# A change to a kernel

A Trainium2 kernel in raw Bass for eight cores. Each change is traced through the code before it is run; then its result is given, and at the end why.

## The inputs

From the reference program:

~~~python
kernel_name = 'mk_prb_d2_jaxref_1024_593dd6'
~~~

The reference program's inputs, by name, type and shape, before any split over the cores:

~~~text
L0_attn_x: float32 [8, 2048, 1024]
L0_attn_conv_w: float32 [1024, 1, 4]
L0_attn_conv_b: float32 [1024]
L0_attn_in_proj_w: float32 [320, 1024]
L0_attn_in_proj_b: float32 [320]
L0_attn_A_log: float32 [64]
L0_attn_out_proj_w: float32 [1024, 64]
L0_attn_out_proj_b: float32 [1024]
L0_ffn_gate_w: float32 [8, 1024]
L0_ffn_gate_bias: float32 [8]
L0_ffn_w1: float32 [8, 1024, 1024]
L0_ffn_w3: float32 [8, 1024, 1024]
L0_ffn_w2: float32 [8, 1024, 1024]
L0_ffn_sw1: float32 [2048, 1024]
L0_ffn_sw3: float32 [2048, 1024]
L0_ffn_sw2: float32 [1024, 2048]
L1_attn_Wq: float32 [1024, 1024]
L1_attn_Wk: float32 [1024, 1024]
L1_attn_Wv: float32 [1024, 1024]
L1_attn_Wo: float32 [1024, 1024]
L1_ffn_router_w: float32 [8, 1024]
L1_ffn_w1: float32 [8, 4096, 1024]
L1_ffn_b1: float32 [8, 4096]
L1_ffn_w2: float32 [8, 1024, 4096]
L1_ffn_b2: float32 [8, 1024]
~~~

## The kernel

This version passes the check below. Parts that the changes do not touch are left out, as marked.

~~~python
import numpy as np
from contextlib import ExitStack
import concourse.bass as bass
import concourse.mybir as mybir
from concourse.bass_utils import run_bass_kernel_spmd
F32 = mybir.dt.float32
BF16 = mybir.dt.bfloat16
I32 = mybir.dt.int32
AF = mybir.ActivationFunctionType
ALU = mybir.AluOpType
AX = mybir.AxisListType
D = 1024
T = 2048
KT = D // 128
NTT = T // 128
CW = 512
NCH = T // CW
# ... lines 18 to 20 left out
NPAIR = D // 128
NBLK = T // 64
F1 = 4 * D
NT = 23
NA = 2 * NT
CHK = 4096
L0ROWS = 6 * 128
# ... lines 28 to 32 left out
def build():
    nc = bass.Bass("TRN2", target_bir_lowering=False)
    def din(name, shape):
        return nc.dram_tensor(name, shape, F32, kind="ExternalInput").ap()
    def scratch(name, shape, dt):
        return nc.dram_tensor(name, shape, dt).ap()
    d_x = din("x", [T, D])
    d_y = nc.dram_tensor("y", [T, D], F32, kind="ExternalOutput").ap()
# ... lines 41 to 49 left out
    d_sh = din("shared", [2 * L0ROWS, CHK])
    d_w0 = din("l0w", [NE * L0ROWS, CHK])
    d_w1 = din("l1w", [NE * L1ROWS, CHK])
# ... lines 53 to 55 left out
    d_wo = din("wo", [128, KT * D])
    d_xn0 = scratch("s_xn0", [T, D], BF16)
    d_xm = scratch("s_xm", [T, D], F32)
    d_y0 = scratch("s_y0", [NT * 256, D], F32)
    d_x1 = scratch("s_x1", [T, D], F32)
    d_xn1 = scratch("s_xn1", [T, D], BF16)
    d_q = scratch("s_q", [D, T], BF16)
    d_k = scratch("s_k", [D, T], BF16)
    d_v = scratch("s_v", [T, D], BF16)
# ... lines 65 to 67 left out
    d_ot = scratch("s_ot", [D, T], BF16)
    with ExitStack() as top:
        et = top.enter_context
        def sem(name):
            return et(nc.semaphore(name))
# ... lines 73 to 77 left out
        def tsb(ctx, name, w, dt=F32, p=128):
            return ctx.enter_context(nc.sbuf_tensor(name, [p, w], dt))
# ... lines 80 to 99 left out
        wA = tsb(top, "wA", 8 * CHK, BF16)
        yb = wA[0:DS + 1, 6 * CHK:6 * CHK + T]
        outpw = wA[0:DS + 1, 6 * CHK + T:6 * CHK + T + D]
        w_row0 = sem("w_row0")
        w_row1 = sem("w_row1")
        tok0 = sem("tok0")
        tok1 = sem("tok1")
# ... lines 107 to 112 stand in the diff
            return g.indirect_dma_start(
                out=dst, out_offset=None, in_=table,
                in_offset=bass.IndirectOffsetOnAxis(ap=idx, axis=0),
                element_offset=off, bounds_check=bound, oob_is_err=False)
        def router_tables(ctx, rt):
# ... lines 118 to 124 left out
            r["tl"] = tsb(ctx, f"{rt}_tl", NE)
# ... lines 126 to 145 left out
        def per_tok1(ts, c0=0, w=NTT):
            return bass.AP(ts, c0, [[w, 128], [1, NTT], [1, 1]])
        def over_tok(ts):
            return bass.AP(ts, 0, [[NE, 128], [0, NTT], [1, NE]])
        def route_dve(v, l, r, n):
# ... lines 151 to 230 left out
                v.tensor_reduce(bass.AP(r["tl"], 0, [[NE, 128], [1, NE], [1, 1]]),
                                bass.AP(r["cnt"], 0, [[NE * NE, 128], [NE, NE], [1, NE]]),
                                axis=AX.X, op=ALU.add)
# ... lines 234 to 258 left out
            if n == 11:
# ... lines 260 to 272 left out
                v.scalar_tensor_tensor(r["sm"][:], r["et"][:], float(L1ROWS if l else L0ROWS), r["sm"][:],
# ... lines 274 to 280 left out
            if 12 <= n < 20:
# ... lines 282 to 284 left out
                for i in range(4):
# ... lines 286 to 288 left out
                    c0 = i * 2 * NA
                    v.tensor_scalar(r["oha"][q % 2][:, c0:c0 + NA], coli[:, 0:NA],
                                    r["abf"][:, j:j + 1], rowi[:, 0:1], ALU.is_equal, ALU.mult)
                    v.tensor_scalar(r["oha"][q % 2][:, c0 + NA:c0 + 2 * NA], coli[:, 0:NA],
# ... lines 293 to 318 left out
        def chunk_copy(g, dst, src, done):
            g.dma_start(out=dst, in_=src).then_inc(done, 16)
        TP = T + 4
# ... lines 322 to 325 left out
        def ln0_stage():
            with ExitStack() as ctx:
# ... lines 328 to 341 left out
                zr = tsb(ctx, "zr", T, F32, DS)
                br = tsb(ctx, "br", T, F32, DS)
                cr = tsb(ctx, "cr", T, F32, DS)
# ... lines 345 to 356 left out
                normed = lsem("n0_normed")
# ... lines 358 to 373 left out
                def _(s):
                    def store(q):
                        s.wait_ge(normed, q + 1)
                        s.dma_start(out=d_xn0[q * 128:(q + 1) * 128, :], in_=xnr[q % 3][:]).then_inc(xn_st[q % 3], 16)
                    for tt in range(NTT):
                        if tt >= 4:
                            s.wait_ge(normed, tt - 3)
# ... lines 381 to 393 left out
                def _(g):
# ... lines 395 to 402 left out
                    def part(ts, w, c0, a):
                        return bass.AP(ts, c0, [[KT * w, 128], [w, KT], [1, a]])
# ... lines 405 to 410 left out
                    g.drain()
                    g.tensor_copy(gwb[:], gw[:])
                    for j in range(DCONV):
                        g.tensor_tensor(bass.AP(gwt, j * KT * 3 * DS, [[DCONV * KT * 3 * DS, 128], [3 * DS, KT], [1, 3 * DS]]),
# ... lines 415 to 420 stand in the diff
                def _(t):
                    def logits(q):
                        t.wait_ge(evicted, q + 1)
                        for k in range(KT):
                            t.matmul(bank(7, 384 + q * NE, 384 + (q + 1) * NE), xcol(k, q * 128, (q + 1) * 128),
                                     gatew[:, k * NE:(k + 1) * NE], start=(k == 0), stop=(k == KT - 1))
                    def project(c):
# ... lines 428 to 438 left out
                        n = CW - 1 if c == NCH - 1 else CW
# ... lines 440 to 451 left out
                    for tt in range(NTT):
                        t.wait_ge(normed, tt + 1)
# ... lines 454 to 464 left out
                    project(NCH - 1)
                @blk.scalar
                def _(s):
# ... lines 468 to 490 left out
                    def soft(c):
                        if c == 0:
                            s.wait_ge(bias_r, 1)
                        if c == NCH - 1:
# ... lines 495 to 511 left out
                    proj_out(NCH - 1)
# ... lines 513 to 518 left out
                def _(v):
# ... lines 520 to 540 left out
                    def norm(tt):
# ... lines 542 to 549 left out
                        v.drain().then_inc(normed, 1)
# ... lines 551 to 585 left out
                    for c in range(NCH):
                        b = c % 2
                        cols = slice(c * CW, (c + 1) * CW)
                        if c == 2:
                            proj_out(3)
                            v.wait_ge(pev_a, NCH)
                            for dst, q in ((zr, 9), (br, 10), (cr, 11)):
                                v.tensor_scalar(dst[:, T - 1:T], sm[:, q:q + 1], -1.0, None, ALU.mult)
                            v.drain().then_inc(last_r, 1)
                        v.wait_ge(pev_a, c + 1)
                        v.tensor_scalar(t2[b][:], zr[:, cols], sm[:, 6:7], 0.0, ALU.add, ALU.max)
# ... lines 597 to 612 left out
                        v.scalar_tensor_tensor(t6[b][:], br[:, cols], sm[:, 7:8], t6[b][:], ALU.add, ALU.mult)
# ... lines 614 to 616 left out
                        v.drain()
                        v.scalar_tensor_tensor(yb[0:DS, cols], cr[:, cols], sm[:, 8:9], hs[b][:], ALU.add, ALU.mult)
                        v.drain().then_inc(state, 1)
        def w_up(w, which, fm, k):
# ... lines 621 to 627 stand in the diff
                  16: 12, 17: 13, 18: 14, 19: 15, 20: 16, 21: 17, 22: 18, 23: 19, 26: 20}
        def shared0_stage(wB, hs, xg):
            with ExitStack() as ctx:
                r = router_tables(ctx, "r0")
# ... lines 632 to 637 left out
                dn_mm = lsem("s0_dn")
                y_fr = lsem("s0_yfr")
# ... lines 640 to 644 left out
                def _(g):
                    last_w = g.to_reg(NE * L0ROWS - 1)
                    last_t = g.to_reg(T - 1)
                    g.wait_ge(w_row0, 1)
                    for j in range(6):
                        gather(g, wB[:, j * CHK:(j + 1) * CHK], d_w0, wrow_i[0][:, 0:1], last_w,
                               j * 128 * CHK).then_inc(wb_ld[j], 16)
# ... lines 652 to 670 left out
                def _(t):
                    g = d = 0
                    for kind, c in SH_ORDER:
                        if kind == "up":
                            for fm in range(KT):
# ... lines 676 to 678 left out
                                if c == 0:
                                    t.wait_ge(wa_ld[fm // 2], 16)
                                for which in range(2):
                                    for k in range(KT):
                                        mm = t.matmul(bank(2 * which + g % 2), w_up(wA, which, fm, k),
# ... lines 684 to 690 left out
                        else:
                            t.wait_ge(hdone, c + 1)
                            for j in (4, 5):
                                t.wait_ge(wa_ld[j], 16)
                            for tl in range(4):
                                for n in range(2):
                                    if d >= 3:
                                        t.wait_ge(y_fr, d - 2)
                                    for fm in range(KT):
                                        t.matmul(bank(4 + d % 3), hs[c % 2][:, fm * CW + tl * 128:fm * CW + (tl + 1) * 128],
                                                 w_dn(wA, fm, n), start=(fm == 0), stop=False)
                                    t.matmul(bank(4 + d % 3), yb[:, c * CW + tl * 128:c * CW + (tl + 1) * 128],
                                             outpw[:, n * CW:(n + 1) * CW], start=False, stop=True).then_inc(dn_mm, 1)
                                    d += 1
                @blk.scalar
                def _(s):
                    s.preload_act_table(AF.Silu)
                    for g in range(KT * NCH):
# ... lines 709 to 717 left out
                def _(v):
                    g = d = 0
                    for kind, c in SH_ORDER:
                        if kind == "up":
                            if c >= 2:
                                v.wait_ge(dn_mm, 8 * (c - 1))
# ... lines 724 to 731 left out
                        else:
                            for tl in range(4):
                                q = 4 * c + tl
                                v.wait_ge(a_ld[q % 3], 16 * (q // 3 + 1))
                                for n in range(2):
                                    v.wait_ge(dn_mm, d + 1)
                                    cols = slice(n * CW, (n + 1) * CW)
                                    v.tensor_add(acc[q % 3][:, cols], acc[q % 3][:, cols], bank(4 + d % 3)).then_inc(y_fr, 1)
                                    d += 1
                                v.drain().then_inc(row, 1)
        def routed0_stage(wB, hs, xg):
            with ExitStack() as ctx:
# ... lines 744 to 750 left out
                dn_mm = lsem("e0_dn")
                y_fr = lsem("e0_yfr")
                turned = lsem("e0_turned")
                xgt_cp = lsem("e0_xgtcp")
                y_st = [lsem(f"e0_yst{i}") for i in range(4)]
                blk = ctx.enter_context(nc.Block("routed0", no_gpsimd_drain=True))
                @blk.gpsimd
                def _(g):
                    last_w = g.to_reg(NE * L0ROWS - 1)
                    last_t = g.to_reg(T - 1)
                    for i in range(1, NT):
                        if i >= 2:
                            g.wait_ge(turned, 2 * (i - 1))
                        for tl in range(2):
                            gather(g, xg[i % 2][tl][:], d_xn0, tok_i[0][:, 2 * i + tl:2 * i + tl + 1],
                                   last_t).then_inc(xg_ld[i % 2], 16)
# ... lines 767 to 784 stand in the diff
                @blk.tensor
                def _(t):
                    def turn(i):
                        t.wait_ge(xg_ld[i % 2], 32 * (i // 2 + 1))
# ... lines 789 to 797 left out
                    for i in range(NT):
                        t.wait_ge(xgt_cp, 2 * (i + 1))
                        for j in range(4):
                            u = 4 * i + j
                            t.wait_ge(wb_ld[j], 16 * (i + 1))
# ... lines 803 to 809 left out
                                                      w_up(wB, which, 2 * j + f, k),
                                                      xgt[i % 2][:, k * 256:(k + 1) * 256],
                                                      start=(k == 0), stop=(k == KT - 1))
                            mm.then_inc(up_mm, 1)
# ... lines 814 to 823 stand in the diff
                                    mm = t.matmul(bank(4 + d % 2), hs[i % 2][:, fm * 256 + tl * 128:fm * 256 + (tl + 1) * 128],
                                                  w_dn(wB, fm, n), start=(fm == 0), stop=(fm == KT - 1))
                                mm.then_inc(dn_mm, 1)
                                d += 1
# ... lines 828 to 846 left out
                def _(v):
                    d = 0
                    for i in range(NT):
                        for j in range(4):
                            u = 4 * i + j
# ... lines 852 to 862 stand in the diff
                                d += 1
        def shared1_stage(wB, hs):
            with ExitStack() as ctx:
                silu = [tsb(ctx, f"s1_silu{i}", CW, BF16) for i in range(2)]
# ... lines 867 to 877 left out
                dn_mm = lsem("s1_dn")
                y_fr = lsem("s1_yfr")
# ... lines 880 to 882 left out
                normed = lsem("s1_normed")
# ... lines 884 to 891 left out
                def _(g):
                    last_y = g.to_reg(NT * 256 - 1)
                    for q in range(NTT):
# ... lines 895 to 898 left out
                        if 1 <= q <= 3:
                            w = KT * D
                            chunk_copy(g, wB[:, (q - 1) * w:q * w], d_wqkv[:, (q - 1) * w:q * w], s_wqkv[q - 1])
                @blk.sync
                def _(s):
                    def store(q):
                        s.wait_ge(var, q + 1)
                        s.dma_start(out=d_x1[q * 128:(q + 1) * 128, :], in_=acc[q % 4][:]).then_inc(a_st[q % 4], 16)
                        s.wait_ge(normed, q + 1)
                        s.dma_start(out=d_xn1[q * 128:(q + 1) * 128, :], in_=xnr[q % 3][:]).then_inc(n_st[q % 3], 16)
                    for q in range(NTT):
                        if q >= 4:
                            s.wait_ge(a_st[q % 4], 16 * (q // 4))
                            s.wait_ge(normed, q - 3)
# ... lines 913 to 922 left out
                def _(t):
# ... lines 924 to 928 left out
                    def turn(q):
                        if q:
                            logits(q - 1)
                        t.wait_ge(normed, q + 1)
# ... lines 933 to 936 left out
                    for kind, c in SH_ORDER:
                        if kind == "up":
                            for fm in range(KT):
# ... lines 940 to 942 left out
                                if c == 0:
                                    t.wait_ge(wa_ld[fm // 2], 32)
                                for which in range(2):
                                    for k in range(KT):
                                        mm = t.matmul(bank(2 * which + g % 2), w_up(wA, which, fm, k),
# ... lines 948 to 950 left out
                        else:
                            t.wait_ge(hdone, c + 1)
                            for j in (4, 5):
                                t.wait_ge(wa_ld[j], 32)
                            for tl in range(4):
                                for n in range(2):
                                    if d >= 2:
                                        t.wait_ge(y_fr, d - 1)
                                    for fm in range(KT):
                                        mm = t.matmul(bank(4 + d % 2), hs[c % 2][:, fm * CW + tl * 128:fm * CW + (tl + 1) * 128],
                                                      w_dn(wA, fm, n), start=(fm == 0), stop=(fm == KT - 1))
                                    mm.then_inc(dn_mm, 1)
# ... lines 963 to 998 left out
                def _(v):
                    def norm(q):
# ... lines 1001 to 1008 left out
                        v.drain().then_inc(normed, 1)
                    g = d = 0
                    for kind, c in SH_ORDER:
                        if kind == "up":
                            if c >= 2:
                                v.wait_ge(dn_mm, 8 * (c - 1))
# ... lines 1015 to 1020 left out
                        else:
                            for q in range(4 * c, 4 * c + 4):
                                a = acc[q % 4]
                                v.wait_ge(a_ld[q % 4], 16 * (q // 4 + 1))
                                for n in range(2):
                                    v.wait_ge(dn_mm, d + 1)
                                    cols = slice(n * CW, (n + 1) * CW)
                                    v.tensor_add(a[:, cols], a[:, cols], bank(4 + d % 2)).then_inc(y_fr, 1)
# ... lines 1029 to 1044 left out
        def qkv_stage(wB):
            with ExitStack() as ctx:
                r = router_tables(ctx, "r1")
                stg = [tsb(ctx, f"qk_stg{i}", T, BF16) for i in range(3)]
# ... lines 1049 to 1053 left out
                NG = 2 * NPAIR + NTT // 2
                W = KT * D
                @blk.gpsimd
                def _(g):
                    last_w = g.to_reg(NE * L1ROWS - 1)
                    g.wait_ge(w_row1, 1)
                    for j in range(8):
                        gather(g, wA[:, j * CHK:(j + 1) * CHK], d_w1, wrow_i[1][:, 0:1], last_w,
                               j * 128 * CHK).then_inc(wa_ld[j], 16)
                    g.wait_ge(tok1, 1)
                @blk.sync
                def _(s):
                    for q in range(NG):
                        s.wait_ge(ev_a, 2 * (q + 1))
                        s.wait_ge(ev_v, 2 * (q + 1))
                        if q < 2 * NPAIR:
                            dst = (d_q, d_k)[q % 2][(q // 2) * 128:(q // 2 + 1) * 128, :]
                            s.dma_start(out=dst, in_=stg[q % 3][:]).then_inc(st[q % 3], 16)
                        else:
                            a = q - 2 * NPAIR
# ... lines 1074 to 1078 left out
                def _(t):
                    for j in range(2):
                        t.wait_ge(s_wqkv[j], 16)
                    for n in range(4 * NG):
# ... lines 1083 to 1085 left out
                        if q == 2 * NPAIR and c == 0:
                            t.wait_ge(s_wqkv[2], 16)
                        for k in range(KT):
                            if q < 2 * NPAIR:
# ... lines 1090 to 1092 left out
                            else:
                                tt = (q - 2 * NPAIR) * 2 + c // 2
# ... lines 1095 to 1103 left out
                def _(s):
                    s.preload_act_table_set("natural_log_exp_and_others")
                    for m in range(2 * NG):
# ... lines 1107 to 1111 left out
                        s.activation(stg[q % 3][:, c * CW:(c + 1) * CW], bank(n % 6), AF.Copy,
                                     scale=0.125 if q < 2 * NPAIR and q % 2 == 0 else 1.0)
# ... lines 1114 to 1117 left out
                def _(v):
                    for m in range(2 * NG):
# ... lines 1120 to 1124 left out
                        v.tensor_scalar(stg[q % 3][:, c * CW:(c + 1) * CW], bank(n % 6),
                                        0.125 if q < 2 * NPAIR and q % 2 == 0 else 1.0, None, ALU.mult)
# ... lines 1127 to 1133 left out
        CHAIN = {1: "c0", 3: "c1", 4: "c2", 6: "c3", 8: "c4"}
        def woven_order():
            stat = [(u, par, qt, h) for u in range(NPAIR) for par in range(2) for qt in range(NTT) for h in range(2)]
            outs = [(u, qc, kt) for u in range(NPAIR) for qc in range(NCH) for kt in range(NTT)]
# ... lines 1138 to 1157 left out
            def experts(limit, end=False):
                nonlocal spent, nx, burst
                while nx < len(units) and (burst or spent < limit):
# ... lines 1161 to 1168 left out
                    elif burst:
# ... lines 1170 to 1172 left out
            for b in range(beats):
# ... lines 1174 to 1180 left out
                if 0 < hd <= 2 * NPAIR:
# ... lines 1182 to 1187 left out
                if j >= 0:
# ... lines 1189 to 1192 left out
                    if len(lag) > 2:
                        p = lag.pop(0)
                        order.append(("pv",) + p)
                        if p[2] == NTT - 1:
                            order.append(("ofin", p[0], p[1]))
                experts(per * (b + 1), True)
            for p in lag:
                order.append(("pv",) + p)
                if p[2] == NTT - 1:
                    order.append(("ofin", p[0], p[1]))
            while nx < len(units):
# ... lines 1204 to 1213 stand in the diff
                NQ = NTT * NBLK
                mx = [tsb(ctx, f"mx{i}", NQ) for i in range(2)]
                sg = [tsb(ctx, f"sg{i}", NQ) for i in range(2)]
                cm = tsb(ctx, "cm", NQ)
# ... lines 1218 to 1237 left out
                q_in = [[sem(f"w_qin{i}{c}") for c in range(NCH)] for i in range(2)]
# ... lines 1239 to 1241 left out
                o_mm = sem("w_omm")
# ... lines 1243 to 1245 left out
                dn_mm = sem("w_dn")
# ... lines 1247 to 1267 left out
                y_st = [sem(f"w_yst{i}") for i in range(2)]
# ... lines 1269 to 1276 left out
                for st in order:
# ... lines 1278 to 1283 left out
                    elif kind in ("U", "D"):
# ... lines 1285 to 1299 left out
                def chunk_rows(vis):
                    return (vis // NT) * 8 * 128 * CHK
                @blk.gpsimd
                def _(g):
                    last_w = g.to_reg(NE * L1ROWS - 1)
                    last_t = g.to_reg(T - 1)
                    last_b = g.to_reg(NE * 128 - 1)
                    def weights(nv, c):
                        gather(g, wA[:, c * CHK:(c + 1) * CHK], d_w1, wrow_i[1][:, nv % NT:nv % NT + 1],
                               last_w, chunk_rows(nv) + c * 128 * CHK).then_inc(wa_ld[c], 16)
# ... lines 1310 to 1317 left out
                    for st in order:
# ... lines 1319 to 1327 left out
                        elif kind == "D" and st[2] % 2 == 1 and st[1] + 1 < NVIS:
                            vis, j = st[1:]
                            g.wait_ge(dn_mm, 8 * vis + j + 1)
                            weights(vis + 1, 4 + j // 2)
                        elif kind == "X" and st[1] + 1 < NT:
                            i = st[1] + 1
# ... lines 1334 to 1340 stand in the diff
                            g.memset(QA[0][u % 2][64:128, cols], 0.0)
                            g.memset(QA[1][u % 2][0:64, cols], 0.0)
                            g.drain().then_inc(zeroed, 1)
                @blk.sync
                def _(s):
                    def load_q(u, qc):
                        cols = slice(qc * CW, (qc + 1) * CW)
                        for p in range(2):
                            r0 = 64 * p
                            s.dma_start(out=QA[p][u % 2][r0:r0 + 64, cols],
                                        in_=d_q[u * 128 + r0:u * 128 + r0 + 64, cols]).then_inc(q_in[u % 2][qc], 16)
                    def load_k(u):
                        for p in range(2):
                            r0 = 64 * p
                            s.dma_start(out=KA[p][u % 3][r0:r0 + 64, :],
# ... lines 1356 to 1360 left out
                    for u in range(3):
                        load_k(u)
                        if u < 2:
                            for qc in range(NCH):
                                load_q(u, qc)
                            load_v(u)
                    for st in order:
                        kind = st[0]
                        if kind == "ofin":
# ... lines 1370 to 1372 left out
                            s.dma_start(out=d_ot[u * 128:(u + 1) * 128, qc * CW:(qc + 1) * CW],
                                        in_=ots[n % 2][:]).then_inc(ot_st[n % 2], 16)
                            if u + 2 < NPAIR:
                                s.wait_ge(o_mm, nth[("o", u, qc, NTT - 1)] + 1)
                                load_q(u + 2, qc)
                                if qc == NCH - 1:
                                    if u + 3 < NPAIR:
# ... lines 1380 to 1382 left out
                        elif kind == "D" and st[2] >= 6:
# ... lines 1384 to 1387 left out
                            s.dma_start(out=dst[i * 256 + tl * 128:i * 256 + (tl + 1) * 128, :],
                                        in_=yst[tl][:]).then_inc(y_st[tl], 16)
                            if tl == 1 and NT <= vis + 1 < NVIS:
                                i = vis + 1 - NT
                                for tl in range(2):
                                    s.wait_ge(y_st[tl], 16 * (vis + 1))
                                    s.dma_start(out=yst[tl][:], in_=d_yp[i * 256 + tl * 128:i * 256 + (tl + 1) * 128, :]
                                                ).then_inc(yp_ld[tl], 16)
                        elif kind == "X":
# ... lines 1397 to 1399 left out
                        elif kind == "U" and st[2] == 15 and NT <= st[1] + 2 < NVIS:
# ... lines 1401 to 1407 left out
                    for i in range(2):
                        s.wait_ge(ot_st[i], 16 * 16)
                        s.wait_ge(y_st[i], 16 * NVIS)
                        s.wait_ge(xgt_st[i], 16 * len(range(i, NT, 2)))
                @blk.tensor
                def _(t):
                    t.wait_ge(const, 1)
                    for st in order:
# ... lines 1416 to 1418 left out
                        if kind == "s":
# ... lines 1420 to 1426 left out
                            for c in range(2):
                                k0 = (2 * hh + c) * CW
                                mm = t.matmul(unit(place[st], c * CW, (c + 1) * CW), QA[par][u % 2][:, qt * 128:(qt + 1) * 128],
                                              KA[par][u % 3][:, k0:k0 + CW], start=True, stop=True)
                            mm.then_inc(s_mm, 1)
                        elif kind == "turn":
# ... lines 1433 to 1438 left out
                        elif kind == "o":
# ... lines 1440 to 1443 left out
                            for par in range(2):
                                mm = t.matmul(unit(place[st], par * CW, (par + 1) * CW), KA[par][u % 3][:, kt * 128:(kt + 1) * 128],
                                              QA[par][u % 2][:, qc * CW:(qc + 1) * CW], start=True, stop=True)
                            mm.then_inc(o_mm, 1)
                        elif kind == "pv":
# ... lines 1449 to 1453 left out
                            for par in range(2):
                                c0 = kt * 128 + par * 64
                                mm = t.matmul(bank(4, 0, CW, 64 * par, 64 * par + 64), V[u % 2][:, c0:c0 + 64],
# ... lines 1457 to 1459 left out
                        elif kind == "X":
                            t.wait_ge(xg_in, 32 * (st[1] + 1))
                            for tl in range(2):
                                for k in range(KT):
                                    c0 = tl * 1024 + k * 128
                                    tr = t.transpose(unit16(place[st])[:, c0:c0 + 128], xg[tl][:, k * 128:(k + 1) * 128], ident[:])
                            tr.then_inc(x_mm, 1)
                        elif kind == "U":
# ... lines 1468 to 1473 left out
                            if fm % 4 == 0:
                                t.wait_ge(wa_ld[fm // 4], WBASE[fm // 4] + 16 * (vis + 1))
                            for k in range(KT):
                                w0 = (fm // 4) * CHK + k * 512 + (fm % 4) * 128
                                mm = t.matmul(slot(place[st]), wA[:, w0:w0 + 128],
                                              xgt[vis % 2][:, k * 256:(k + 1) * 256], start=(k == 0), stop=(k == KT - 1))
                            mm.then_inc(up_mm, 1)
                        elif kind == "D":
# ... lines 1482 to 1485 left out
                            if tl == 0:
                                t.wait_ge(wa_ld[4 + n], WBASE[4 + n] + 16 * (vis + 1))
                            for fm in range(16):
                                w0 = (4 + n) * CHK + fm * 256
                                mm = t.matmul(slot(place[st]), h[vis % 2][:, fm * 256 + tl * 128:fm * 256 + (tl + 1) * 128],
                                              wA[:, w0:w0 + 256], start=(fm == 0), stop=(fm == 15))
                            mm.then_inc(dn_mm, 1)
                @blk.scalar
                def _(s):
                    s.preload_act_table_set("natural_log_exp_and_others")
                    for st in order:
# ... lines 1497 to 1503 left out
                        elif kind == "c0":
# ... lines 1505 to 1507 left out
                        elif kind == "c1":
# ... lines 1509 to 1511 left out
                        elif kind == "o":
                            n = nth[st]
                            s.wait_ge(o_mm, n + 1)
# ... lines 1515 to 1517 left out
                        elif kind == "U":
# ... lines 1519 to 1525 left out
                        elif kind == "G":
                            vis = st[1]
                            if vis >= 2:
                                s.wait_ge(dn_mm, 8 * (vis - 1))
# ... lines 1530 to 1535 left out
                def _(v):
# ... lines 1537 to 1551 left out
                    for i in range(3):
                        v.tensor_scalar(KA[0][i][64:128, :], es[0][64:128, :].bitcast(BF16), pm[64:128, 0:1], None, ALU.is_equal)
                        v.tensor_scalar(KA[1][i][0:64, :], es[0][0:64, :].bitcast(BF16), pm[0:64, 0:1], None, ALU.is_equal)
                    v.drain().then_inc(const, 1)
                    def seg(ts, c0, n, step=1):
                        return bass.AP(ts, c0, [[NQ, 128], [NBLK, NTT], [step, n]])
                    for st in order:
                        kind = st[0]
                        if kind == "s":
# ... lines 1561 to 1564 left out
                            c0 = qt * NBLK + hh * 16
                            v.tensor_reduce(bass.AP(m, c0, [[NQ, 128], [1, 16], [1, 1]]),
                                            unit(place[st]).rearrange("p (b k) -> p b k", k=64), axis=AX.X, op=ALU.max)
                            v.drain()
                            v.tensor_reduce(rn[:, n % 4:n % 4 + 1], m[:, qt * NBLK:c0 + 16], axis=AX.X, op=ALU.max,
                                            negate=True).then_inc(rmax, 1)
                        elif kind == "sum":
# ... lines 1572 to 1577 left out
                        elif kind == "c0":
# ... lines 1579 to 1583 left out
                        elif kind == "c1":
# ... lines 1585 to 1589 left out
                        elif kind == "c2":
# ... lines 1591 to 1597 left out
                        elif kind == "c3":
# ... lines 1599 to 1605 left out
                        elif kind == "c4":
# ... lines 1607 to 1614 left out
                        elif kind == "turn":
# ... lines 1616 to 1620 left out
                        elif kind == "ofin":
# ... lines 1622 to 1626 left out
                        elif kind == "X":
# ... lines 1628 to 1636 left out
                        elif kind == "D":
                            vis, j = st[1:]
                            n, tl = divmod(j, 2)
                            cols = slice(n * 256, (n + 1) * 256)
                            if n == 0 and vis >= NT:
                                v.wait_ge(yp_ld[tl], 16 * (vis - NT + 1))
                            elif n == 0 and vis:
                                v.wait_ge(y_st[tl], 16 * vis)
                            v.wait_ge(dn_mm, nth[st] + 1)
                            if vis < NT:
# ... lines 1647 to 1655 stand in the diff
                acc = [tsb(ctx, f"f_acc{i}", D) for i in range(6)]
# ... lines 1657 to 1663 stand in the diff
                y_fr = sem("f_yfr")
                used = sem("f_used")
                a_ld = [sem(f"f_ald{i}") for i in range(6)]
                a_st = [sem(f"f_ast{i}") for i in range(6)]
                g_ld = [sem(f"f_gld{i}") for i in range(4)]
                blk = ctx.enter_context(nc.Block("tail", no_gpsimd_drain=True))
# ... lines 1670 to 1676 stand in the diff
                            g.wait_ge(used, q - 3)
                        gather(g, ya[q % 4][:], d_y1, slot_i[1][:, q:q + 1], last_y).then_inc(g_ld[q % 4], 16)
# ... lines 1679 to 1687 stand in the diff
                            s.dma_start(out=acc[q % 6][:], in_=d_x1[q * 128:(q + 1) * 128, :]).then_inc(a_ld[q % 6], 16)
                        if q >= 4:
                            p = q - 4
                            s.wait_ge(used, p + 1)
# ... lines 1692 to 1694 left out
                @blk.tensor
                def _(t):
                    for q in range(NTT):
                        tr = t.transpose(bank16(6 + q // 8, (q % 8) * 128, (q % 8 + 1) * 128, 0, NE),
# ... lines 1699 to 1713 stand in the diff
                def _(v):
                    v.wait_ge(g_tr, 1)
                    for i in range(2):
                        v.tensor_copy(gt[0:NE, i * 1024:(i + 1) * 1024], bank16(6 + i, 0, 1024, 0, NE))
                    v.drain().then_inc(g_cp, 1)
                    for q in range(NTT):
                        a = acc[q % 6]
                        v.wait_ge(a_ld[q % 6], 16 * (q // 6 + 1))
                        for n in range(2):
                            v.wait_ge(mm_s, 2 * q + n + 1)
                            cols = slice(n * CW, (n + 1) * CW)
                            v.tensor_add(a[:, cols], a[:, cols], bank((2 * q + n) % 6)).then_inc(y_fr, 1)
# ... lines 1726 to 1731 left out
        with ExitStack() as front:
# ... lines 1733 to 1736 left out
            wB = tsb(front, "wB", 6 * CHK, BF16)
            hs = [tsb(front, f"hsh{i}", KT * CW, BF16) for i in range(2)]
            with ExitStack() as rows0:
                xg = [[tsb(rows0, f"e0_xg{i}{j}", D, BF16) for j in range(2)] for i in range(2)]
                xg_ld = [lsem(f"e0_xgld{i}") for i in range(2)]
                shared0_stage(wB, hs, xg)
                routed0_stage(wB, hs, xg)
            shared1_stage(wB, hs)
# ... lines 1745 to 1752 stand in the diff
    P = 128
    def part(w):
        return c(w.reshape(-1, P, w.shape[1]).transpose(1, 0, 2).reshape(P, -1))
    perm = np.concatenate([np.arange(DS),
                           DS + 2 * np.arange(DS), DS + 1 + 2 * np.arange(DS),
                           3 * DS + 2 * np.arange(DS), 3 * DS + 1 + 2 * np.arange(DS)])
    inpw = part(c(i["L0_attn_in_proj_w"][perm].T))
    inpb = c(i["L0_attn_in_proj_b"][perm].reshape(5, DS).T)
    convw = c(i["L0_attn_conv_w"][:, 0, :].reshape(KT, P, DCONV).transpose(1, 0, 2).reshape(P, -1))
    convb = c(i["L0_attn_conv_b"].reshape(KT, P).T)
    alog = c(i["L0_attn_A_log"].reshape(DS, 1))
    outpw = c(np.concatenate([i["L0_attn_out_proj_w"].T, i["L0_attn_out_proj_b"].reshape(1, D)], axis=0))
    gatew = part(c(i["L0_ffn_gate_w"].T))
    gbias = c(np.broadcast_to(i["L0_ffn_gate_bias"][None, :], (P, NE)).astype(np.float32))
    routerw = part(c(i["L1_ffn_router_w"].T))
# ... lines 1768 to 1774 stand in the diff
                                      i["L0_ffn_sw2"][:, s * D:(s + 1) * D]) for s in range(2)]))
    def gelu_half(w1, w2):
        a = w1.reshape(4, 512, KT, P).transpose(0, 3, 2, 1).reshape(4 * P, CHK)
        d = w2.T.reshape(16, P, 4, 256).transpose(2, 1, 0, 3).reshape(4 * P, CHK)
# ... lines 1779 to 1782 left out
    l1b1 = c(i["L1_ffn_b1"].reshape(NE, F1 // P, P).transpose(0, 2, 1).reshape(NE * P, F1 // P))
    wqkv = c(np.concatenate([part(i["L1_attn_Wq"]), part(i["L1_attn_Wk"]), part(i["L1_attn_Wv"])], axis=1))
    return dict(convw=convw, convb=convb, inpw=inpw, inpb=inpb, alog=alog, outpw=outpw, gatew=gatew,
                gbias=gbias, routerw=routerw, shared=shared, l0w=l0w, l1w=l1w, l1b1=l1b1,
                l1b2=c(i["L1_ffn_b2"]), wqkv=wqkv, wo=part(i["L1_attn_Wo"]))
# ... lines 1788 to 1800 left out
~~~

## The check

Each version is built for the chip and then run in the instruction-level simulator with its race detector on. The run must end, and the outputs must be finite and agree with the reference within bounds. A version can fail by a data race, a semaphore race, a deadlock, NaN or inf, wrong values, a read of memory that it has not written, or a refusal by the build. The simulator fills memory that was never written with NaN and refuses most reads of bytes that still belong to an earlier tile. The race detector takes semaphore waits and drains, with what follows from them, as order. Queue order serves between TensorE's matmuls and transposes, except in the row-tile case below; on another engine it does not order a compute instruction's write after an earlier compute instruction's read, whatever the distance. It also counts as data races, when nothing orders them, two engines on one PSUM bank and 32-partition quadrant, reads included; two matmuls from different row tiles of one tiling mode into one bank and quadrant; and two Pool instructions in which different Q7 cores both read or both write the same 16 partitions, the cores being counted from each operand's start partition. A wait on an engine's compute instruction covers its earlier compute instructions. Most reads of SBUF or PSUM bytes last written under another tensor's name are refused, padding included.

## Change 1, to the kernel above

~~~diff
--- before.py
+++ after.py
@@ -107,6 +107,7 @@
         wa_ld = [sem(f"wa_ld{j}") for j in range(8)]
         wb_ld = [sem(f"wb_ld{j}") for j in range(6)]
         s_wqkv = [sem(f"s_wqkv{j}") for j in range(3)]
+        wo_ld = sem("wo_ld")
         s_small = sem("s_small")
         s_cast = sem("s_cast")
         def gather(g, dst, table, idx, bound, off=0):
@@ -415,6 +416,7 @@
                                         part(gw, 3 * DS, 0, 3 * DS),
                                         bass.AP(convw, j, [[KT * DCONV, 128], [DCONV, KT], [0, 3 * DS]]), ALU.mult)
                     g.drain().then_inc(folded, 1)
+                    g.wait_ge(normed, NTT - 4)
                     for j in range(6):
                         chunk_copy(g, wA[:, j * CHK:(j + 1) * CHK], d_sh[j * 128:(j + 1) * 128, :], wa_ld[j])
                 @blk.tensor
@@ -621,7 +623,7 @@
             c0 = (fm // 2) * CHK + which * 2048 + k * 256 + (fm % 2) * 128
             return w[:, c0:c0 + 128]
         def w_dn(w, fm, n):
-            c0 = (4 + fm // 4) * CHK + (fm % 4) * 1024 + n * CW
+            c0 = (4 + n) * CHK + fm * CW
             return w[:, c0:c0 + CW]
         SH_ORDER = [("up", 0), ("up", 1), ("dn", 0), ("up", 2), ("dn", 1), ("up", 3), ("dn", 2), ("dn", 3)]
         PIECE0 = {0: 0, 1: 1, 4: 2, 5: 3, 6: 4, 7: 5, 8: 6, 9: 7, 12: 8, 13: 9, 14: 10, 15: 11,
@@ -767,18 +769,18 @@
                         for j in range(6):
                             if j < 4:
                                 g.wait_ge(up_mm, 4 * (i - 1) + j + 1)
-                            elif j == 4:
-                                g.wait_ge(dn_mm, 4 * i)
+                            else:
+                                g.wait_ge(dn_mm, 4 * (i - 1) + 2 * (j - 4) + 2)
                             gather(g, wB[:, j * CHK:(j + 1) * CHK], d_w0, wrow_i[0][:, i:i + 1], last_w,
                                    j * 128 * CHK).then_inc(wb_ld[j], 16)
-                        if i == 2:
-                            for j in range(6):
-                                chunk_copy(g, wA[:, j * CHK:(j + 1) * CHK], d_sh[L0ROWS + j * 128:L0ROWS + (j + 1) * 128, :],
-                                           wa_ld[j])
+                        if i % 3 == 0 and i < 21:
+                            j = i // 3 - 1
+                            chunk_copy(g, wA[:, j * CHK:(j + 1) * CHK], d_sh[L0ROWS + j * 128:L0ROWS + (j + 1) * 128, :],
+                                       wa_ld[j])
                 @blk.sync
                 def _(s):
                     for q in range(2 * NT):
-                        s.wait_ge(y_fr, 2 * (q + 1))
+                        s.wait_ge(y_fr, 4 * (q // 2) + 3 + q % 2)
                         s.dma_start(out=d_y0[q * 128:(q + 1) * 128, :], in_=yr[q % 4][:]).then_inc(y_st[q % 4], 16)
                     for i in range(4):
                         s.wait_ge(y_st[i], 16 * len(range(i, 2 * NT, 4)))
@@ -814,10 +816,9 @@
                         if i + 1 < NT:
                             turn(i + 1)
                         t.wait_ge(hdone, i + 1)
-                        for j in (4, 5):
-                            t.wait_ge(wb_ld[j], 16 * (i + 1))
-                        for tl in range(2):
-                            for n in range(2):
+                        for n in range(2):
+                            t.wait_ge(wb_ld[4 + n], 16 * (i + 1))
+                            for tl in range(2):
                                 if d >= 2:
                                     t.wait_ge(y_fr, d - 1)
                                 for fm in range(KT):
@@ -852,11 +853,11 @@
                             v.wait_ge(silu_s, u + 1)
                             v.tensor_mul(hs[i % 2][:, j * CW:(j + 1) * CW], silu[u % 2][:], bank(2 + u % 2)).then_inc(hmul, 1)
                         v.drain().then_inc(hdone, 1)
-                        for tl in range(2):
-                            q = 2 * i + tl
-                            if q >= 4:
-                                v.wait_ge(y_st[q % 4], 16 * (q // 4))
-                            for n in range(2):
+                        for n in range(2):
+                            for tl in range(2):
+                                q = 2 * i + tl
+                                if n == 0 and q >= 4:
+                                    v.wait_ge(y_st[q % 4], 16 * (q // 4))
                                 v.wait_ge(dn_mm, d + 1)
                                 v.tensor_copy(yr[q % 4][:, n * CW:(n + 1) * CW], bank(4 + d % 2))
                                 v.drain().then_inc(y_fr, 1)
@@ -1204,10 +1205,9 @@
                 order.append(units[nx])
                 nx += 1
             return order
-        def woven_stage():
+        def woven_stage(KA):
             with ExitStack() as ctx:
                 QA = [[tsb(ctx, f"qa{p}{i}", T, BF16) for i in range(2)] for p in range(2)]
-                KA = [[tsb(ctx, f"ka{p}{i}", T, BF16) for i in range(3)] for p in range(2)]
                 V = [tsb(ctx, f"v{i}", NTT * 128, BF16) for i in range(2)]
                 PT = [tsb(ctx, f"pt{i}", 2 * CW, BF16) for i in range(3)]
                 es = [tsb(ctx, f"es{i}", 2 * CW) for i in range(2)]
@@ -1334,7 +1334,13 @@
                             g.wait_ge(x_mm, i)
                             for tl in range(2):
                                 gather(g, xg[tl][:], d_xn1, tok_i[1][:, 2 * i + tl:2 * i + tl + 1], last_t).then_inc(xg_in, 16)
-                        elif kind == "ofin" and st[1] + 2 < NPAIR:
+                        elif kind == "ofin" and st[1] + 3 >= NPAIR and st[1] + 1 < NPAIR and st[2] == NCH - 1:
+                            u = st[1]
+                            g.wait_ge(o_mm, 64 * (u + 1))
+                            for p in range(2):
+                                i = 2 * (u + 3 - NPAIR) + p
+                                g.dma_start(out=KA[p][u % 3][:], in_=d_wo[:, i * T:(i + 1) * T]).then_inc(wo_ld, 16)
+                        if kind == "ofin" and st[1] + 2 < NPAIR:
                             u, qc = st[1:]
                             g.wait_ge(o_mm, nth[("o", u, qc, NTT - 1)] + 1)
                             cols = slice(qc * CW, (qc + 1) * CW)
@@ -1647,9 +1653,9 @@
                                 v.tensor_copy(yst[tl][:, cols], slot(place[st])).then_inc(y_ev, 1)
                             else:
                                 v.tensor_add(yst[tl][:, cols], yst[tl][:, cols], slot(place[st])).then_inc(y_ev, 1)
-        def tail_stage():
+        def tail_stage(KA):
             with ExitStack() as ctx:
-                wo = tsb(ctx, "wo_s", KT * D, BF16)
+                wo = [KA[i % 2][(NPAIR - 3 + i // 2) % 3] for i in range(4)]
                 b2 = tsb(ctx, "b2_s", D, BF16, NE)
                 gt = tsb(ctx, "gt", T, BF16, NE)
                 ot = tsb(ctx, "ot", NPAIR * T, BF16)
@@ -1657,7 +1663,7 @@
                 ya = [tsb(ctx, f"f_ya{i}", D) for i in range(4)]
                 yv = [tsb(ctx, f"f_yv{i}", D) for i in range(4)]
                 w_ld = sem("f_wld")
-                o_ld = sem("f_old")
+                o_ld = [sem(f"f_old{c}") for c in range(NCH)]
                 g_tr = sem("f_gtr")
                 g_cp = sem("f_gcp")
                 mm_s = sem("f_mm")
@@ -1670,7 +1676,6 @@
                 @blk.gpsimd
                 def _(g):
                     last_y = g.to_reg(NT * 256 - 1)
-                    g.dma_start(out=wo[:], in_=d_wo).then_inc(w_ld, 16)
                     g.dma_start(out=b2[:], in_=d_b2).then_inc(w_ld, 16)
                     for q in range(NTT):
                         if q >= 4:
@@ -1679,9 +1684,15 @@
                         gather(g, yv[q % 4][:], d_y1, slot_i[1][:, NTT + q:NTT + q + 1], last_y).then_inc(g_ld[q % 4], 16)
                 @blk.sync
                 def _(s):
-                    s.dma_start(out=ot[:].rearrange("p (u t) -> p u t", u=NPAIR),
-                                in_=d_ot.rearrange("(u p) t -> p u t", p=128)).then_inc(o_ld, 16)
+                    def load_o(c):
+                        cols = slice(c * CW, (c + 1) * CW)
+                        s.dma_start(out=ot[:].rearrange("p (u t) -> p u t", u=NPAIR)[:, :, cols],
+                                    in_=d_ot.rearrange("(u p) t -> p u t", p=128)[:, :, cols]).then_inc(o_ld[c], 16)
+                    load_o(0)
                     for q in range(NTT + 4):
+                        if q == 4:
+                            for c in range(1, NCH):
+                                load_o(c)
                         if q < NTT:
                             if q >= 6:
                                 s.wait_ge(a_st[q % 6], 16 * (q // 6))
@@ -1699,15 +1710,17 @@
                                          gdense[:, q * NE:(q + 1) * NE], ident[:])
                     tr.then_inc(g_tr, 1)
                     t.wait_ge(g_cp, 1)
-                    t.wait_ge(w_ld, 32)
-                    t.wait_ge(o_ld, 16)
+                    t.wait_ge(w_ld, 16)
+                    t.wait_ge(wo_ld, 64)
                     for d in range(2 * NTT):
                         q, n = divmod(d, 2)
+                        if d % 8 == 0:
+                            t.wait_ge(o_ld[d // 8], 16)
                         if d >= 6:
                             t.wait_ge(y_fr, d - 5)
                         for u in range(NPAIR):
                             t.matmul(bank(d % 6), ot[:, u * T + q * 128:u * T + (q + 1) * 128],
-                                     wo[:, u * D + n * CW:u * D + (n + 1) * CW], start=(u == 0), stop=False)
+                                     wo[u // 2][:, (u % 2) * D + n * CW:(u % 2) * D + (n + 1) * CW], start=(u == 0), stop=False)
                         t.matmul(bank(d % 6), gt[0:NE, q * 128:(q + 1) * 128], b2[0:NE, n * CW:(n + 1) * CW],
                                  start=False, stop=True).then_inc(mm_s, 1)
                 @blk.vector
@@ -1745,8 +1758,10 @@
             nc.clear_and_free_semaphores(l0_sems)
             nc.all_engine_barrier()
             qkv_stage(wB)
-        woven_stage()
-        tail_stage()
+        with ExitStack() as back:
+            KA = [[tsb(back, f"ka{p}{i}", T, BF16) for i in range(3)] for p in range(2)]
+            woven_stage(KA)
+            tail_stage(KA)
     return nc
 def _prep_weights(i):
     c = np.ascontiguousarray
@@ -1768,7 +1783,7 @@
     def swiglu(w1, w3, w2):
         a = w1.reshape(4, 256, KT, P).transpose(0, 3, 2, 1).reshape(4, P, KT * 256)
         b = w3.reshape(4, 256, KT, P).transpose(0, 3, 2, 1).reshape(4, P, KT * 256)
-        d = w2.T.reshape(2, 4, P, D).transpose(0, 2, 1, 3).reshape(2, P, 4 * D)
+        d = w2.T.reshape(8, P, 2, 512).transpose(2, 1, 0, 3).reshape(2, P, CHK)
         return np.concatenate([np.concatenate([a, b], axis=2), d], axis=0).reshape(6 * P, CHK)
     l0w = c(np.concatenate([swiglu(i["L0_ffn_w1"][e], i["L0_ffn_w3"][e], i["L0_ffn_w2"][e]) for e in range(NE)]))
     shared = c(np.concatenate([swiglu(i["L0_ffn_sw1"][s * D:(s + 1) * D], i["L0_ffn_sw3"][s * D:(s + 1) * D],
~~~

### Trace

**Step 1, the hunks.**
- `wo_ld`: a new top-level semaphore.
- ln0 Pool: `g.wait_ge(normed, NTT - 4)` before the six copies into wA chunks 0 to 5.
- `w_dn`: column base becomes `(4 + n) * CHK + fm * CW`; it is used on wA (shared0, shared1) and wB (routed0).
- routed0 Pool: chunks 4 and 5 each get a `dn_mm` wait; the wA refills move from i == 2 to one per third i.
- routed0 sync: new `y_fr` target for each stored row tile.
- routed0 TensorE: n outer, tl inner, one `wb_ld[4 + n]` wait per n.
- routed0 VectorE: the same loop swap, with the `y_st` wait at n == 0.
- `woven_stage(KA)`: KA is taken from outside.
- woven Pool: DMAs of `d_wo` into KA at two ofin steps; the QA memset branch becomes `if`.
- `tail_stage(KA)`: `wo` is four KA tensors; `o_ld` is a list; `w_ld` needs 16; `wo_ld` needs 64.
- Main body: stack `back` holds KA over both stages.
- Host: `swiglu` reorders d.

**Step 2, the ln0 wait.** Can Pool block something that norm number 12 needs? `normed` comes from VectorE, `v.drain().then_inc(normed, 1)`. Pool's `folded` increment stands before the new wait, so nothing gated on folding is held. Behind the wait are only the six copies, whose `wa_ld` is first read by `t.wait_ge(wa_ld[fm // 2], 16)` in shared0. NTT is 16, so the target 12 is reached. The yb and outpw regions start at 6*CHK, outside the copies.

**Step 3, w_dn against the host.** `w2.T.reshape(8, P, 2, 512).transpose(2, 1, 0, 3)` puts w2.T[fm*128+p, n*512+c] at block n, row p, column fm*512+c. The kernel reads chunk 4+n, columns fm*512 to fm*512+511. For fm = 7 the end is 4096 = CHK. The contraction row fm*128+p agrees with the old layout's f index. The experts and both shared halves pass through the same `swiglu`, so all three users see the new layout. shared0 and shared1 still wait for both chunks.

**Step 4, routed0 weights.** Does chunk 4 get overwritten while still read? Per i, TensorE counts d = 4i (n0 tl0), 4i+1 (n0 tl1), 4i+2 (n1 tl0), 4i+3 (n1 tl1). For i = 1 Pool waits `dn_mm` 2 for chunk 4 and 4 for chunk 5. Chunk 4 is read only by n = 0, the first two. For i = 22 the values are 86 and 88, with 84 groups before i = 21; correct again. Reading side: `t.wait_ge(wb_ld[4 + n], 16 * (i + 1))` covers exactly the chunk that `w_dn` names.

Is there a cycle? Pool's trip i needs the down matmuls of i-1. TensorE's trip i-1 calls `turn(i)` before them, needing xg(i), and Pool issues that gather at the head of its trip i, before the weights. So no cycle closes there.

**Step 5, the wA refills.** i = 3, 6, 9, 12, 15, 18 give j = 0 to 5, all six. i = 21 is excluded. Each `wa_ld[j]` therefore reaches 32, as shared1 waits for. The count per semaphore is unchanged, so the later WBASE sums are not shifted. The copies are later than before, with wA's shared0 readers in an earlier block.

**Step 6, routed0 output.** `y_fr` goes up in d order. q = 2i is complete after 4i+3 evictions, q = 2i+1 after 4i+4; the formula `4 * (q // 2) + 3 + q % 2` gives 3, 4, 7, 8 up to 91, 92 for q = 44, 45. Each increment sits on a drain, so the earlier n = 0 half is covered too.

VectorE's reuse: at i = 2, q = 4 and 5 wait for `y_st[0]` and `y_st[1]` at 16, in the n = 0 pass, before the first write of either. The n = 1 pass adds to the same yr tile, which sync cannot store until after it. PSUM: group d uses bank 4+d%2 on both engines, and TensorE waits `y_fr` d-1, which is eviction d-2. The order of d is the same on both sides. For hs, VectorE has waited on all of `dn_mm` through i-1 before it writes for i+1.

**Step 7, KA as the home of wo.** NPAIR is 8. The condition picks u = 5 and u = 6 with qc = 3. For u = 5: i = 0, 1 into KA[0][2], KA[1][2]. For u = 6: i = 2, 3 into KA[0][0], KA[1][0]. The tail's list gives (5+i//2)%3 = 2, 2, 0, 0 with parity i%2: the same tensors. Columns i*2048 hold pairs 2i and 2i+1, and the tail reads `wo[u // 2]` at `(u % 2) * D`. u = 7 reads wo[3] from column 1024; the end is 2048 = T.

Is a KA slot still wanted? Slot 2 serves u = 2, 5; slot 0 serves 0, 3, 6; u = 7 uses slot 1, untouched. Readers are the "s" and "o" matmuls. `o_mm` 64*(u+1) is 384 for u = 5, all "o" of pairs 0 to 5, given outs ordered by u. The scores of a pair come before its outputs through the selection, and matmuls complete in program order, as the PSUM page of the Trainium skill states. Hence both kinds of read have ended. The K loads and the VectorE mask rows precede those reads through the load semaphore (its wait left out) and `const`.

Does Pool hang? ("o", u, 3, 15) precedes its pv and ofin in order, so the awaited matmul precedes the step, and what it needs from Pool stands earlier in Pool's list. For u = 5 the memset branch waited on the same count, 5*64+48+16 = 384.

**Step 8, the `if`.** Turning `elif` into `if` changes nothing for other kinds, since it tests "ofin" itself. With u = 5, qc = 3 both branches run, so QA still gets its zeros and `zeroed` its increment. u = 6 has no memset, as before.

**Step 9, the DMA itself.** The source is fp32, the destination bf16. The DMA page allows a cast only from GpSimd, and this is issued by `g`. Four DMAs of 16 give 64, and the only waiter asks for the full 64, so a mixture of partial completions cannot satisfy it. KA stays allocated across both stages, so a copy in flight at the end of woven lands in owned bytes, and all 128 partitions are written under the name that is read.

**Step 10, tail loads.** `load_o(c)` writes columns c*512 to c*512+511 of each of eight blocks, partitions first on both sides. d = 0, 8, 16, 24 wait `o_ld[0..3]`; d = 8 is q = 4, token 512, the first of c = 1. Sync issues c = 1 to 3 at q = 4, ahead of `s.wait_ge(used, p + 1)`, so TensorE cannot starve. `d_ot` stores were awaited by `s.wait_ge(ot_st[i], 16 * 16)`. `w_ld` now has one DMA, and the wait is 16.

**Step 11, space.** Woven's own sum is unchanged. The tail trades 16384 bytes for 24576. Its printed tiles with wA make 186368 bytes per partition, against about 212992; lines 80 to 99 are left out, so no total can be formed.

**Step 12, weighing.** No fault was found. The riskiest new access is the write of wo into KA during the woven stage, closed by `g.wait_ge(o_mm, 64 * (u + 1))` and read behind `t.wait_ge(wo_ld, 64)`. What remains open is the unseen top-level space. The forecast is a pass.

Verdict before the run: it passes the check (chance of passing: 90 in 100).

### Result

The version passed the check. It also gave the right result on a Trainium2 chip.

## Why change 1 passed

A near version deadlocked:

~~~text
DeadlockException: Deadlock detected!
simulate(): machine quiescent with 5 timeline(s) still parked — deadlock:
  Core 0: PE is stuck at I-28785 (EventSemaphore, just before kernel.py:1435): w_zeroed (Sem138) is 23 and must be >= 24. Everything found on this core that adds to it has run; PL I-13046 (Drain, just before kernel.py:114) is the last in program order.
  Core 0: DVE is stuck at I-41567 (EventSemaphore, just before kernel.py:1572): w_smm (Sem152) is 472 and must be >= 473. PE I-28787 (Matmult, kernel.py:1435) would add 1, but comes 2 instructions after I-28785, where PE is stuck; 39 more instructions would add to it.
[cut]
~~~

From that version to this one:

~~~diff
--- before.py
+++ after.py
@@ -1341,5 +1341,5 @@
                                 i = 2 * (u + 3 - NPAIR) + p
                                 g.dma_start(out=KA[p][u % 3][:], in_=d_wo[:, i * T:(i + 1) * T]).then_inc(wo_ld, 16)
-                        elif kind == "ofin" and st[1] + 2 < NPAIR:
+                        if kind == "ofin" and st[1] + 2 < NPAIR:
                             u, qc = st[1:]
                             g.wait_ge(o_mm, nth[("o", u, qc, NTT - 1)] + 1)
~~~

The easiest place to break is the Pool step where pair 5 ends its last column chunk. The new test `st[1] + 3 >= NPAIR and st[1] + 1 < NPAIR and st[2] == NCH - 1` picks u = 5 and 6 with qc = 3. The memset test `st[1] + 2 < NPAIR` picks u = 0 to 5, four chunks each: 24 steps, each ending in `g.drain().then_inc(zeroed, 1)`. Both hold at u = 5, qc = 3.

The near version had `elif` there, so the load of wo replaced that memset. Its message shows it: `w_zeroed` is 23 and must be >= 24, and everything that adds to it has run. PE stays before I-28787, and DVE, short of `w_smm` 473, waits behind it. With `if kind == "ofin" and st[1] + 2 < NPAIR:` both bodies run and the 24th increment arrives. The rule comes from the code and the message: a branch that takes a step from an if/elif chain also takes its increments.

The write into KA itself is held by `g.wait_ge(o_mm, 64 * (u + 1))`, 384 and 448, and read behind `t.wait_ge(wo_ld, 64)`. A version without that wait: not run.

The trace in hindsight. The forecast was right. Step 8 decided it: with `if`, u = 5, qc = 3 runs both the wo load and the memset, and the near run lost exactly that one increment, 23 of 24. Step 12 ranked the KA write as the riskiest access; no run here tests that wait. The result settles the space that step 11 could not total. Step 7's K-load order rested on a left-out wait, while its mask order has the printed `t.wait_ge(const, 1)`; its order of scores before outputs rested partly on left-out lines of `woven_order`. For the K-load order and the order of scores before outputs, the simulator and chip passes agree with both.

To carry over. When a new branch is put into an if/elif chain of a woven order, evaluate both conditions for every step they share and recount the increments of the later branch against its waiter.
